# A change to a kernel

A Trainium2 kernel in Tile for eight cores. Each change is traced through the code before it is run; then its result is given, and at the end why.

## The inputs

From the reference program:

~~~python
kernel_name = 'mk_adaln_d1_jaxref_r4_e501ff'
_drawn_inputs = setup_float32
def setup_float32(seed: int=0):
    np.random.seed(seed)
    _w = jnp.asarray
    def _L0_attn_setup():
        import jax, jax.numpy as jnp
        import numpy as np
        N_HEAD = 16
        key = jax.random.key(0)
        k1, k2, k3 = jax.random.split(key, 3)
        B, T, C = (4, 512, 512)
        x = jax.random.normal(k1, (B, T, C), dtype=jnp.float32)
        W_attn = jax.random.normal(k2, (3 * C, C), dtype=jnp.float32) * 0.02
        W_proj = jax.random.normal(k3, (C, C), dtype=jnp.float32) * 0.02
        return {'x': x, 'W_attn': W_attn, 'W_proj': W_proj}
    _L0_attn_in = _L0_attn_setup()
    def _L0_ffn_setup():
        import jax, jax.numpy as jnp
        import numpy as np
        B, P = (32, 64)
        DIMS = [512, 1024, 1024, 512]
        key = jax.random.key(0)
        ks = jax.random.split(key, 7)
        def lin(k, fan_out, fan_in):
            s = 1.0 / np.sqrt(fan_in)
            return jax.random.uniform(k, (fan_out, fan_in), jnp.float32, -s, s)
        return {'classifier_input': jax.random.normal(ks[0], (B, P, DIMS[0]), jnp.float32), 'W1': lin(ks[1], DIMS[1], DIMS[0]), 'b1': jax.random.uniform(ks[2], (DIMS[1],), jnp.float32, -0.02, 0.02), 'W2': lin(ks[3], DIMS[2], DIMS[1]), 'b2': jax.random.uniform(ks[4], (DIMS[2],), jnp.float32, -0.02, 0.02), 'W3': lin(ks[5], DIMS[3], DIMS[2]), 'b3': jax.random.uniform(ks[6], (DIMS[3],), jnp.float32, -0.02, 0.02)}
    _L0_ffn_in = _L0_ffn_setup()
    _L0_c = _w((lambda *s: np.random.randn(*s).astype(np.float32) * 0.05)(8, 512))
    _L0_wmod = _w((lambda *s: np.random.randn(*s).astype(np.float32) * 0.05)(512, 6 * 512) * 512 ** (-0.5))
    _d = {'L0_attn_x': _L0_attn_in['x'], 'L0_attn_W_attn': _L0_attn_in['W_attn'], 'L0_attn_W_proj': _L0_attn_in['W_proj'], 'L0_ffn_W1': _L0_ffn_in['W1'], 'L0_ffn_b1': _L0_ffn_in['b1'], 'L0_ffn_W2': _L0_ffn_in['W2'], 'L0_ffn_b2': _L0_ffn_in['b2'], 'L0_ffn_W3': _L0_ffn_in['W3'], 'L0_ffn_b3': _L0_ffn_in['b3'], 'L0_c': _L0_c, 'L0_wmod': _L0_wmod}
    _x0 = _d['L0_attn_x']
    _d['L0_attn_x'] = jax.random.normal(jax.random.fold_in(jax.random.key(0), 1), (8, 512, 512), dtype=_x0.dtype)
    del _x0
    return _d
def setup_float32(seed=0):
    import zlib
    import numpy as np
    out = dict(_drawn_inputs(seed))
    spreads = {}
    factors = {'L0_attn_W_attn': 8.0,
     'L0_attn_W_proj': 8.0,
     'L0_ffn_W1': 10.56,
     'L0_ffn_b1': 64.0,
     'L0_ffn_b2': 64.0,
     'L0_ffn_b3': 63.723,
     'L0_ffn_W2': 2.973}
    for name, (base, spread) in spreads.items():
        noise = np.random.default_rng([zlib.crc32(name.encode()), seed]).standard_normal(out[name].shape)
        drawn = base * np.exp(spread * noise) if base else spread * noise
        out[name] = jnp.asarray(drawn.astype(out[name].dtype))
    for name, factor in factors.items():
        out[name] = (out[name] * factor).astype(out[name].dtype)
    return out
def setup_inputs():
    return {k: jnp.asarray(v).astype(jnp.bfloat16) for k, v in setup_float32(0).items()}
~~~

## The kernel

This version passes the check below. Lines that stand in the diff are not repeated here, as marked.

~~~python
import concourse.bass as bass
import concourse.tile as tile
from concourse import mybir
from concourse.libnrt import PhysicalAddress, TRN2_NUM_CORES_PER_NODE
from concourse.replica_groups import (
    get_dma_mask_from_physical,
    logical_to_physical_core_id,
)
F32 = mybir.dt.float32
BF16 = mybir.dt.bfloat16
ALU = mybir.AluOpType
ACT = mybir.ActivationFunctionType
AX = mybir.AxisListType
ENG = mybir.EngineType
P = 128
# ... lines 16 to 26 stand in the diff
    phys0 = logical_to_physical_core_id(mine - rank, node)
    me = logical_to_physical_core_id(mine, node)
    target = PhysicalAddress.from_phys(phys0, node_id=node)
    mask = get_dma_mask_from_physical(me, phys0)
    return rank, target.pnc, target.rid, mask
def kernel(tc, ins, outs):
    nc = tc.nc
    x = ins["L0_attn_x"][0]
    c = ins["L0_c"]
    wat, wpr = ins["L0_attn_W_attn"], ins["L0_attn_W_proj"]
    w1, w2, w3 = ins["L0_ffn_W1"], ins["L0_ffn_W2"], ins["L0_ffn_W3"]
    b1, b2, b3 = ins["L0_ffn_b1"], ins["L0_ffn_b2"], ins["L0_ffn_b3"]
    wmod = ins["L0_wmod"]
    out = outs[0]
    V, S, G, T = nc.vector, nc.scalar, nc.gpsimd, nc.tensor
    from contextlib import ExitStack
# ... lines 43 to 68 stand in the diff
        nc.sync.dma_start(out=b_sb[16:20, :], in_=b3.rearrange("(k p) -> k p", p=P))
        nc.sync.dma_start(out=wm[:, :, 1024:3072], in_=wmr[:, :, 1024:3072])
        nc.sync.dma_start_transpose(out=wpT[:], in_=wpr[:, :])
        for f in range(2):
            nc.sync.dma_start_transpose(
                out=w1T[:, :, f * 512:(f + 1) * 512], in_=w1[f * 512:(f + 1) * 512, :])
        for f in range(4):
            nc.sync.dma_start_transpose(
                out=w2T[:, :, f * 256:(f + 1) * 256], in_=w2[f * 256:(f + 1) * 256, :])
        for f in range(2):
            nc.sync.dma_start_transpose(
                out=w3T[:, :, f * 256:(f + 1) * 256], in_=w3[f * 256:(f + 1) * 256, :])
        ident = cp.tile([P, P], BF16, name="ident")
# ... lines 82 to 87 stand in the diff
        V.memset(ones[:], 1.0)
        M = []
        for i in range(4):
# ... lines 91 to 116 stand in the diff
            for j in range(j0, j1):
                for k in range(4):
                    T.matmul(mp[:, j - j0, :], lhsT=wm[:, k, j * P:(j + 1) * P],
                             rhs=sc[:, :, k], start=(k == 0), stop=(k == 3))
            V.tensor_reduce(out=md[:, j0:j1], in_=mp[:], axis=AX.X, op=ALU.add)
        def layernorm(src, dst, w):
            n = len(src)
            st = wk.tile([P, n, 6], F32, name="st" + w)
            mv = wk.tile([P, n, 2], F32, name="mv" + w)
# ... lines 126 to 135 stand in the diff
        xn = cp.tile([P, 4, 512], BF16, name="xn")
        for i in (0, 2):
            layernorm([x_sb[:, i, :], x_sb[:, i + 1, :]], [xn[:, i, :], xn[:, i + 1, :]], "1")
        mod_cols(0, 8)
        V.tensor_scalar(out=md[:, 4:8], in0=md[:, 4:8], scalar1=1.0, scalar2=None, op0=ALU.add)
        h1T = cp.tile([P, 4, 512], BF16, name="h1T")
        for ct in range(4):
            tp = ps.tile([P, 512], BF16, name="tp", tag="s")
            for i in range(4):
                T.transpose(tp[:, i * P:(i + 1) * P], xn[:, i, ct * P:(ct + 1) * P], ident[:])
            if ct % 2:
                S.activation(h1T[:, ct, :], tp[:], ACT.Identity, bias=md[:, ct:ct + 1], scale=md[:, 4 + ct:5 + ct])
# ... lines 148 to 154 stand in the diff
        maskT = cp.tile([P, P], BF16, name="maskT")
        G.memset(maskT[:], 0.0)
        G.affine_select(out=maskT[:], in_=maskT[:], compare_op=ALU.is_ge, fill=-1e30,
                        base=0, pattern=[[1, P]], channel_multiplier=-1)
        sel4 = cp.tile([P, 4], BF16, name="sel4")
        G.memset(sel4[:], 0.0)
        for r in range(4):
            G.affine_select(out=sel4[:], in_=sel4[:], compare_op=ALU.not_equal, fill=-1.0,
                            base=-32 * r, pattern=[[-1, 4]], channel_multiplier=1)
        sel = cp.tile([P, 4, P], BF16, name="sel")
        G.tensor_copy(out=sel[:], in_=sel4[:, :, None].to_broadcast([P, 4, P]))
# ... lines 166 to 363 stand in the diff
                    total = 0
                    for r in range(1, 8):
                        src = logical_to_physical_core_id((arm.logical % TRN2_NUM_CORES_PER_NODE) + r, arm.pa.node_id)
                        me = logical_to_physical_core_id(arm.logical % TRN2_NUM_CORES_PER_NODE, arm.pa.node_id)
                        total += get_dma_mask_from_physical(src, me).bit_count()
# ... lines 369 to 374 stand in the diff
~~~

## The check

Each version is built for the chip and then run in the instruction-level simulator with its race detector on. The run must end, and the outputs must be finite and agree with the reference within bounds. A version can fail by a data race, a semaphore race, a deadlock, NaN or inf, wrong values, a read of memory that it has not written, or a refusal by the build. The simulator fills memory that was never written with NaN and refuses most reads of bytes that still belong to an earlier tile. Tile gives a tile its slot at its first write; tiles of one tag take their slots in the order in which the code first writes them, while other ready work may be reordered; a deadlock over slots is found when the kernel is built.

## Change 1, to the kernel above

~~~diff
--- before.py
+++ after.py
@@ -16,11 +16,70 @@
 BATCH = ("core_a", "core_b", "hbm")
 NG = {0: 4, 1: 2, 2: 1, 3: 1}
 SCALE = float(32.0 ** -0.5)
+SBANKS = 5
+ORDER = (3, 2, 1, 0)
+SPLIT = ((0, 1), (2, 3))
+LEAD = 90
+TAIL = (-20, -20, -20, -20)
 def input_shard_spec():
     return {
         "L0_attn_x": (BATCH, None, None),
         "L0_c": (BATCH, None),
     }
+class Plan:
+    CROSS, SAME = 0.2, 0.1
+    def __init__(self, slots):
+        self.free = {k: [0.0] * n for k, n in slots.items()}
+        self.left, self.jobs, self.log = [], [], []
+    def add(self, name, prio, cost, run, deps=(), mode=None, take=(), give=(), after=0.0):
+        job = dict(name=name, prio=prio, cost=cost, run=run, deps=[d for d in deps if d], mode=mode,
+                   take=list(take), give=list(give), after=after, end=None, eng=None)
+        self.left.append(job)
+        return job
+    def start(self, job, eng, busy, mode):
+        t = max(busy[eng], job["after"])
+        for d in job["deps"]:
+            if d["end"] is None:
+                return None
+            lag = 0.0 if eng == d["eng"] == "PE" else self.SAME if eng == d["eng"] else self.CROSS
+            t = max(t, d["end"] + lag)
+        for pool in set(job["take"]):
+            n = job["take"].count(pool)
+            have = sorted(self.free[pool])
+            if len(have) < n:
+                return None
+            t = max(t, have[n - 1] + self.CROSS)
+        if eng == "PE" and job["mode"] != mode:
+            t = max(t, busy[eng] + 0.11)
+        return t
+    def trace(self):
+        busy, mode = {"PE": 0.0, "ACT": 0.0, "DVE": 0.0, "POOL": 0.0}, None
+        while self.left:
+            ready = []
+            for job in self.left:
+                best = None
+                for eng, cost in job["cost"].items():
+                    t = self.start(job, eng, busy, mode)
+                    if t is not None and (best is None or t + cost < best[0] + job["cost"][best[1]]):
+                        best = (t, eng)
+                if best:
+                    ready.append((best[0], best[1], job))
+            t0, eng, _ = min(ready, key=lambda r: (r[0], r[2]["prio"]))
+            t, eng, job = min((r for r in ready if r[1] == eng and r[0] <= t0 + 0.15),
+                              key=lambda r: (r[2]["prio"], r[0]))
+            self.left.remove(job)
+            for pool in job["take"]:
+                self.free[pool].sort()
+                self.free[pool].pop(0)
+            if eng == "PE":
+                mode = job["mode"]
+            job["eng"], job["end"] = eng, t + job["cost"][eng]
+            busy[eng] = job["end"]
+            for pool in job["give"]:
+                self.free[pool].append(job["end"])
+            self.log.append((t, job["end"], eng, job["name"]))
+            job["run"](eng)
+        return max(busy.values())
 def rank0_route(arm):
     node, rank = arm.pa.node_id, arm.logical % 8
     mine = arm.logical % TRN2_NUM_CORES_PER_NODE
@@ -43,26 +102,25 @@
     with ExitStack() as ctx:
         cp = ctx.enter_context(tc.sbuf_pool(name="const", bufs=1))
         wk = ctx.enter_context(tc.sbuf_pool(name="work", bufs=2))
-        ps = ctx.enter_context(tc.psum_pool(name="ps", bufs=5))
-        po = ctx.enter_context(tc.psum_pool(name="po", bufs=1))
-        pg = ctx.enter_context(tc.psum_pool(name="pg", bufs=2))
+        ps = ctx.enter_context(tc.psum_pool(name="ps", bufs=SBANKS))
+        pg = ctx.enter_context(tc.psum_pool(name="pg", bufs=8 - SBANKS))
         S.preload_act_table_set("natural_log_exp_and_others")
-        c_sb = cp.tile([4, P], BF16, name="c_sb")
-        nc.sync.dma_start(out=c_sb[:], in_=c[0, :].rearrange("(k p) -> k p", p=P))
         x_sb = cp.tile([P, 4, 512], BF16, name="x_sb")
+        c_sb = cp.tile([P, 4], BF16, name="c_sb")
+        S.dma_start(out=c_sb[:], in_=c[0, :].rearrange("(k p) -> p k", p=P))
         for i in range(4):
             nc.sync.dma_start(out=x_sb[:, i, :], in_=x[i * P:(i + 1) * P, :])
         wm = cp.tile([P, 4, 3072], BF16, name="wm")
         wmr = wmod.rearrange("(k p) j -> p k j", p=P)
-        nc.sync.dma_start(out=wm[:, :, 0:1024], in_=wmr[:, :, 0:1024])
+        for j in (0, 512):
+            nc.sync.dma_start(out=wm[:, :, j:j + 512], in_=wmr[:, :, j:j + 512])
         waT = cp.tile([P, 4, 1536], BF16, name="waT")
         wpT = cp.tile([P, 4, 512], BF16, name="wpT")
         w1T = cp.tile([P, 4, 1024], BF16, name="w1T")
         w2T = cp.tile([P, 8, 1024], BF16, name="w2T")
         w3T = cp.tile([P, 8, 512], BF16, name="w3T")
-        for f in range(3):
-            nc.sync.dma_start_transpose(
-                out=waT[:, :, f * 512:(f + 1) * 512], in_=wat[f * 512:(f + 1) * 512, :])
+        for f0, f1 in ((0, 256), (512, 768), (1024, 1536), (256, 512), (768, 1024)):
+            nc.sync.dma_start_transpose(out=waT[:, :, f0:f1], in_=wat[f0:f1, :])
         b_sb = cp.tile([20, P], BF16, name="b_sb")
         nc.sync.dma_start(out=b_sb[0:8, :], in_=b1.rearrange("(k p) -> k p", p=P))
         nc.sync.dma_start(out=b_sb[8:16, :], in_=b2.rearrange("(k p) -> k p", p=P))
@@ -82,6 +140,15 @@
         G.memset(ident[:], 0.0)
         G.affine_select(out=ident[:], in_=ident[:], compare_op=ALU.not_equal, fill=1.0,
                         base=0, pattern=[[-1, P]], channel_multiplier=1)
+        zero = cp.tile([P, 512], BF16, name="zero")
+        V.memset(zero[:], 0.0)
+        warm = ps.tile([P, 512], F32, name="warm", tag="s")
+        for k in range(20):
+            T.matmul(warm[:], lhsT=zero[:, 0:P], rhs=zero[:], start=True, stop=True)
+        eps = cp.tile([P, 1], F32, name="eps")
+        V.memset(eps[:], 1e-5)
+        one = cp.tile([P, 1], F32, name="one")
+        V.memset(one[:], 1.0)
         mhalf = cp.tile([P, 4], F32, name="mhalf")
         G.memset(mhalf[:], -0.5)
         ones = cp.tile([P, P], BF16, name="ones")
@@ -91,26 +158,19 @@
             m = cp.tile([P, P], BF16, name=f"M{i}")
             V.memset(m[:], 0.0)
             M.append(m)
-        cc2 = wk.tile([4, 2, P], F32, name="cc2")
-        V.tensor_scalar(out=cc2[:, 0, :], in0=c_sb[:], scalar1=0.0, scalar2=None, op0=ALU.min)
-        V.tensor_scalar(out=cc2[:, 1, :], in0=c_sb[:], scalar1=0.0, scalar2=-2.0, op0=ALU.max, op1=ALU.mult)
-        V.tensor_tensor(out=cc2[:, 1, :], in0=cc2[:, 1, :], in1=c_sb[:], op=ALU.add)
-        ce = wk.tile([4, 2, P], F32, name="ce")
-        S.activation(ce[:], cc2[:], ACT.Exp)
-        th = wk.tile([4, P], F32, name="th")
-        V.tensor_scalar(out=th[:], in0=ce[:, 1, :], scalar1=1.0, scalar2=None, op0=ALU.add)
-        V.reciprocal(out=th[:], in_=th[:])
-        V.tensor_tensor(out=th[:], in0=th[:], in1=ce[:, 0, :], op=ALU.mult)
+        ca = wk.tile([P, 4], F32, name="ca")
+        S.activation(ca[:], c_sb[:], ACT.Abs)
+        S.activation(ca[:], ca[:], ACT.Exp, scale=-1.0)
+        S.activation(ca[:], ca[:], ACT.Ln, bias=one[:])
+        th = wk.tile([P, 4], F32, name="th")
+        V.scalar_tensor_tensor(out=th[:], in0=c_sb[:], scalar=0.0, in1=ca[:], op0=ALU.min, op1=ALU.subtract)
+        S.activation(th[:], th[:], ACT.Exp)
         V.tensor_tensor(out=th[:], in0=th[:], in1=c_sb[:], op=ALU.mult)
-        scp = pg.tile([P, 3, 4], BF16, name="scp", tag="g")
+        sc = cp.tile([P, 3, 4], BF16, name="sc")
         for q in range(3):
-            part = wk.tile([4, P], BF16, name="part", bufs=3)
-            V.tensor_copy(out=part[:], in_=th[:])
-            T.transpose(scp[:, q, :], part[:], ident[0:4, 0:4])
+            V.tensor_copy(out=sc[:, q, :], in_=th[:])
             if q < 2:
-                V.tensor_tensor(out=th[:], in0=th[:], in1=part[:], op=ALU.subtract)
-        sc = cp.tile([P, 3, 4], BF16, name="sc")
-        V.tensor_copy(out=sc[:], in_=scp[:])
+                V.tensor_tensor(out=th[:], in0=th[:], in1=sc[:, q, :], op=ALU.subtract)
         md = cp.tile([P, 24], F32, name="md")
         def mod_cols(j0, j1):
             mp = pg.tile([P, j1 - j0, 3], F32, name="mp", tag="g")
@@ -126,10 +186,9 @@
             for k in range(n):
                 V.bn_stats(out=st[:, k, :], in_=src[k])
                 V.bn_aggr(out=mv[:, k, :], in_=st[:, k, :])
-            ve = wk.tile([P, n], F32, name="ve" + w)
-            V.tensor_scalar(out=ve[:], in0=mv[:, :, 1], scalar1=1e-5, scalar2=None, op0=ALU.add)
             rs = wk.tile([P, n], F32, name="rs" + w)
-            G.tensor_tensor(out=rs[:], in0=ve[:], in1=mhalf[:, 0:n], op=ALU.pow)
+            S.activation(rs[:], mv[:, :, 1], ACT.Ln, bias=eps[:])
+            S.activation(rs[:], rs[:], ACT.Exp, scale=-0.5)
             for k in range(n):
                 V.tensor_scalar(out=dst[k], in0=src[k], scalar1=mv[:, k, 0:1], scalar2=rs[:, k:k + 1],
                                 op0=ALU.subtract, op1=ALU.mult)
@@ -148,7 +207,7 @@
             else:
                 V.tensor_scalar(out=h1T[:, ct, :], in0=tp[:], scalar1=md[:, 4 + ct:5 + ct],
                                 scalar2=md[:, ct:ct + 1], op0=ALU.mult, op1=ALU.add)
-        maskn = cp.tile([P, P], F32, name="maskn")
+        maskn = cp.tile([P, P], BF16, name="maskn")
         G.memset(maskn[:], 0.0)
         G.affine_select(out=maskn[:], in_=maskn[:], compare_op=ALU.is_ge, fill=-1e30,
                         base=0, pattern=[[-1, P]], channel_multiplier=1)
@@ -166,198 +225,285 @@
         QT = cp.tile([P, 4, 512], BF16, name="QT")
         KT = cp.tile([P, 4, 512], BF16, name="KT")
         vsb = cp.tile([P, 4, 512], BF16, name="vsb")
-        def qk(g):
-            for ft, dst in ((g, QT), (4 + g, KT)):
-                qp = pg.tile([P, 512], F32, name="qp", tag="g")
+        plan = Plan({"s": SBANKS, "g": 8 - SBANKS})
+        add = plan.add
+        def cols(n):
+            return n / 1950.0
+        def copy(dst, src):
+            def run(eng):
+                if eng == "ACT":
+                    S.activation(dst, src[0], ACT.Copy)
+                else:
+                    V.tensor_copy(out=dst, in_=src[0])
+            return run
+        EVAC = {"ACT": 0.5, "DVE": 0.62}
+        def qk(g, prio):
+            out = []
+            for ft, dst, after in ((g, QT, 2.7 * (g > 1)), (4 + g, KT, 3.9 * (g > 1))):
+                qp = []
+                def mm(eng, ft=ft, qp=qp):
+                    qp.append(pg.tile([P, 512], F32, name="qp", tag="g")[:])
+                    for ct in range(4):
+                        T.matmul(qp[0], lhsT=waT[:, ct, ft * P:(ft + 1) * P], rhs=h1T[:, ct, :],
+                                 start=(ct == 0), stop=(ct == 3))
+                m = add(f"qk{ft}", prio, {"PE": cols(2048)}, mm, take="g", after=after)
+                out.append(add(f"qke{ft}", prio, EVAC, copy(dst[:, g, :], qp), [m], give="g"))
+            return out
+        def vproj(i, prio):
+            vp = []
+            def mm(eng):
+                vp.append(pg.tile([P, 512], F32, name="vp", tag="g")[:])
                 for ct in range(4):
-                    T.matmul(qp[:], lhsT=waT[:, ct, ft * P:(ft + 1) * P], rhs=h1T[:, ct, :],
+                    T.matmul(vp[0], lhsT=h1T[:, ct, i * P:(i + 1) * P], rhs=waT[:, ct, 1024:1536],
                              start=(ct == 0), stop=(ct == 3))
-                S.activation(dst[:, g, :], qp[:], ACT.Copy)
-        def vproj(i):
-            vp = pg.tile([P, 512], F32, name="vp", tag="g")
-            for ct in range(4):
-                T.matmul(vp[:], lhsT=h1T[:, ct, i * P:(i + 1) * P], rhs=waT[:, ct, 1024:1536],
-                         start=(ct == 0), stop=(ct == 3))
-            S.activation(vsb[:, i, :], vp[:], ACT.Copy)
+            m = add(f"v{i}", prio, {"PE": cols(2048)}, mm, take="g", after=1.5)
+            return add(f"ve{i}", prio, EVAC, copy(vsb[:, i, :], vp), [m], give="g")
         gb_sb = cp.tile([P, 3, 512], BF16, name="gb_sb")
-        wpS = cp.tile([P, 4, 512], BF16, name="wpS")
-        w3S = cp.tile([P, 8, 512], BF16, name="w3S")
-        w1S = cp.tile([P, 4, 1024], BF16, name="w1S")
         bT = cp.tile([P, 20], F32, name="bT")
         b1T = cp.tile([P, 8], F32, name="b1T")
-        def fold_gates():
-            bp = pg.tile([P, 20], BF16, name="bp", tag="g")
-            T.transpose(bp[:], b_sb[:], ident[0:20, 0:20])
-            V.tensor_copy(out=bT[:], in_=bp[:])
-            mod_cols(8, 24)
-            V.tensor_scalar(out=md[:, 16:20], in0=md[:, 16:20], scalar1=1.0, scalar2=None, op0=ALU.add)
-            gate = cp.tile([P, 12], F32, name="gate")
-            for o, j in ((0, 8), (4, 20)):
-                ab = wk.tile([P, 4], F32, name="ab")
-                V.tensor_scalar(out=ab[:], in0=md[:, j:j + 4], scalar1=-1.0, scalar2=0.25, op0=ALU.mult, op1=ALU.max)
-                V.tensor_tensor(out=ab[:], in0=ab[:], in1=md[:, j:j + 4], op=ALU.max)
-                sg = wk.tile([P, 4], F32, name="sg")
-                V.tensor_scalar(out=sg[:], in0=md[:, j:j + 4], scalar1=0.0, scalar2=2.0, op0=ALU.is_ge, op1=ALU.mult)
-                V.scalar_tensor_tensor(out=gate[:, o:o + 4], in0=sg[:], scalar=-1.0, in1=ab[:], op0=ALU.add, op1=ALU.mult)
-            V.tensor_tensor(out=gate[:, 8:12], in0=gate[:, 4:8], in1=bT[:, 16:20], op=ALU.mult)
+        gate = cp.tile([P, 12], F32, name="gate")
+        def folds(prio):
+            reduced = []
+            for half in (0, 1):
+                j0, mp = 8 + 8 * half, []
+                def mm(eng, j0=j0, mp=mp):
+                    mp.append(pg.tile([P, 8, 3], F32, name="mp", tag="g"))
+                    for j in range(8):
+                        for k in range(4):
+                            T.matmul(mp[0][:, j, :], lhsT=wm[:, k, (j0 + j) * P:(j0 + j + 1) * P],
+                                     rhs=sc[:, :, k], start=(k == 0), stop=(k == 3))
+                def red(eng, j0=j0, mp=mp):
+                    V.tensor_reduce(out=md[:, j0:j0 + 8], in_=mp[0][:], axis=AX.X, op=ALU.add)
+                m = add(f"mod{half}", prio, {"PE": 0.9}, mm, take="g", after=11.4)
+                reduced.append(add(f"modr{half}", prio, {"DVE": 0.1}, red, [m], give="g"))
+            bp = []
+            def biasT(eng):
+                bp.append(pg.tile([P, 20], BF16, name="bp", tag="g"))
+                T.transpose(bp[0][:], b_sb[:], ident[0:20, 0:20])
+            bt = add("bt", prio, {"PE": 0.05}, biasT, take="g", after=5.5)
+            bt = add("btc", prio, {"DVE": 0.1}, lambda eng: V.tensor_copy(out=bT[:], in_=bp[0][:]), [bt], give="g")
+            def gates(eng):
+                md2 = md[:, 8:24].rearrange("p (a b) -> p a b", b=4)[:, 0:4:3, :]
+                ab = wk.tile([P, 2, 4], F32, name="ab")
+                sg = wk.tile([P, 2, 4], F32, name="sg")
+                V.tensor_scalar(out=ab[:], in0=md2, scalar1=-1.0, scalar2=0.25, op0=ALU.mult, op1=ALU.max)
+                V.tensor_scalar(out=sg[:], in0=md2, scalar1=0.0, scalar2=2.0, op0=ALU.is_ge, op1=ALU.mult)
+                V.tensor_tensor(out=ab[:], in0=ab[:], in1=md2, op=ALU.max)
+                V.tensor_scalar(out=md[:, 16:20], in0=md[:, 16:20], scalar1=1.0, scalar2=None, op0=ALU.add)
+                V.scalar_tensor_tensor(out=gate[:, 0:8].rearrange("p (a b) -> p a b", b=4), in0=sg[:], scalar=-1.0,
+                                       in1=ab[:], op0=ALU.add, op1=ALU.mult)
+                V.tensor_tensor(out=gate[:, 8:12], in0=gate[:, 4:8], in1=bT[:, 16:20], op=ALU.mult)
+            gt = add("gates", prio, {"DVE": 0.85}, gates, reduced + [bt])
+            rows = []
             for q in range(3):
-                gp = pg.tile([P, 512], F32, name="gp", tag="g")
-                for ct in range(4):
-                    dg = wk.tile([P, P], BF16, name="dg", bufs=4)
-                    G.tensor_scalar(out=dg[:], in0=ident[:], scalar1=gate[:, q * 4 + ct:q * 4 + ct + 1], scalar2=None, op0=ALU.mult)
-                    T.matmul(gp[:, ct * P:(ct + 1) * P], lhsT=ones[:], rhs=dg[:], start=True, stop=True)
-                S.activation(gb_sb[:, q, :], gp[:], ACT.Copy)
-                if q == 0:
-                    G.tensor_tensor(out=wpS[:], in0=wpT[:], in1=gb_sb[:, 0:1, :].to_broadcast([P, 4, 512]), op=ALU.mult)
-        def fold_w1():
-            for ct in range(4):
-                V.tensor_scalar(out=w1S[:, ct, :], in0=w1T[:, ct, :], scalar1=md[:, 16 + ct:17 + ct], scalar2=None, op0=ALU.mult)
-            sbr = wk.tile([P, 4], BF16, name="sbr")
-            V.tensor_copy(out=sbr[:], in_=md[:, 12:16])
-            b1p = pg.tile([P, 8], F32, name="b1p", tag="g")
-            for ft in range(8):
-                for ct in range(4):
-                    T.matmul(b1p[:, ft:ft + 1], lhsT=w1T[:, ct, ft * P:(ft + 1) * P], rhs=sbr[:, ct:ct + 1],
-                             start=(ct == 0), stop=(ct == 3))
-            V.tensor_tensor(out=b1T[:], in0=b1p[:], in1=bT[:, 0:8], op=ALU.add)
-        def fold_w3():
-            for hh in range(2):
-                G.tensor_tensor(out=w3S[:, hh * 4:hh * 4 + 4, :], in0=w3T[:, hh * 4:hh * 4 + 4, :],
-                                in1=gb_sb[:, 1:2, :].to_broadcast([P, 4, 512]), op=ALU.mult)
+                dgs, gp = [], []
+                def diag(eng, q=q, dgs=dgs):
+                    for ct in range(4):
+                        dg = wk.tile([P, P], BF16, name="dg", bufs=12)
+                        V.tensor_scalar(out=dg[:], in0=ident[:], scalar1=gate[:, q * 4 + ct:q * 4 + ct + 1],
+                                        scalar2=None, op0=ALU.mult)
+                        dgs.append(dg)
+                def spread(eng, dgs=dgs, gp=gp):
+                    gp.append(pg.tile([P, 512], F32, name="gp", tag="g")[:])
+                    for ct in range(4):
+                        T.matmul(gp[0][:, ct * P:(ct + 1) * P], lhsT=ones[:], rhs=dgs[ct][:], start=True, stop=True)
+                d = add(f"diag{q}", prio + q, {"DVE": 0.65}, diag, [gt])
+                m = add(f"gp{q}", prio + q, {"PE": cols(512)}, spread, [d], take="g")
+                rows.append(add(f"gpe{q}", prio + q, EVAC, copy(gb_sb[:, q, :], gp), [m], give="g"))
+            wps = [add(f"wp{c}", prio + 1, {"DVE": 0.35}, lambda eng, c=c: V.tensor_tensor(
+                out=wpT[:, c, :], in0=wpT[:, c, :], in1=gb_sb[:, 0, :], op=ALU.mult), [rows[0]], after=13.5)
+                for c in range(4)]
+            b1p, sbr = [], wk.tile([P, 4], BF16, name="sbr")
+            def b1mm(eng):
+                b1p.append(pg.tile([P, 8], F32, name="b1p", tag="g"))
+                for ft in range(8):
+                    for ct in range(4):
+                        T.matmul(b1p[0][:, ft:ft + 1], lhsT=w1T[:, ct, ft * P:(ft + 1) * P], rhs=sbr[:, ct:ct + 1],
+                                 start=(ct == 0), stop=(ct == 3))
+            sb = add("sbr", prio + 1, {"DVE": 0.08}, lambda eng: V.tensor_copy(out=sbr[:], in_=md[:, 12:16]), reduced)
+            m = add("b1mm", prio + 2, {"PE": 0.9}, b1mm, [sb], take="g", after=17.5)
+            b1 = add("b1", prio + 2, {"DVE": 0.1}, lambda eng: V.tensor_tensor(
+                out=b1T[:], in0=b1p[0][:], in1=bT[:, 0:8], op=ALU.add), [m, bt], give="g")
+            w1s = [add(f"w1{c}", prio + 3, {"DVE": 0.41}, lambda eng, c=c: V.tensor_scalar(
+                out=w1T[:, c, :], in0=w1T[:, c, :], scalar1=md[:, 16 + c:17 + c], scalar2=None, op0=ALU.mult),
+                [gt, m]) for c in range(4)]
+            w3s = [add(f"w3{c}", prio + 3, {"POOL": 2.05}, lambda eng, c=c: G.tensor_tensor(
+                out=w3T[:, 2 * c:2 * c + 2, :], in0=w3T[:, 2 * c:2 * c + 2, :],
+                in1=gb_sb[:, 1:2, :].to_broadcast([P, 2, 512]), op=ALU.mult), [rows[1]], after=31.0) for c in range(4)]
+            return wps, rows, w1s + [b1], w3s
         aT = [cp.tile([P, 4, P], BF16, name=f"aT{i}") for i in range(4)]
-        def att_scores(i, g0):
-            ng = NG[i]
-            tiles = [ps.tile([P, ng, (i + 1) * P], F32, name="sq", tag="s") for r in range(4)]
-            for gi in range(ng):
+        def attention(i, g0, prio, qkdeps, vdeps):
+            ng, n = NG[i], i + 1
+            w = ng * n * P
+            name = f"{i}{g0}"
+            sq, mp, mT, sk, PT = {}, [], [], [], []
+            def scores(rs):
+                def run(eng):
+                    for r in rs:
+                        sq[r] = ps.tile([P, ng, n * P], F32, name="sq", tag="s")
+                    for r in rs:
+                        T.matmul(sq[r][:, :, i * P:n * P], lhsT=ident[:], rhs=maskn[:, None, :].to_broadcast([P, ng, P]),
+                                 start=True, stop=False, skip_group_check=True)
+                    for gi in range(ng):
+                        for r in rs:
+                            pr = slice(32 * r, 32 * r + 32)
+                            T.matmul(sq[r][:, gi, :], lhsT=QT[pr, g0 + gi, i * P:n * P], rhs=KT[pr, g0 + gi, 0:n * P],
+                                     start=False, stop=(gi == ng - 1), skip_group_check=True)
+                return run
+            mx = []
+            for rs in SPLIT:
+                m = add(f"S{name}.{rs[0]}", prio - LEAD, {"PE": len(rs) * cols(ng * P) + cols(w) + 0.11}, scores(rs), qkdeps,
+                        mode=32, take="s" * len(rs))
+                for r in rs:
+                    mx.append(add(f"mx{name}.{r}", prio - LEAD, {"DVE": w / 960.0 + 0.065}, lambda eng, r=r: V.tensor_reduce(
+                        out=M[i][:, 32 * r + g0:32 * r + g0 + ng], in_=sq[r][:], axis=AX.X, op=ALU.max), [m], give="s"))
+            def maxT(eng):
+                mp.append(ps.tile([P, P], BF16, name="mtp", tag="s"))
+                T.transpose(mp[0][:], M[i][:], ident[:])
+            def maxcopy(eng):
+                mT.append(wk.tile([P, P], BF16, name="mT", bufs=3))
+                V.tensor_copy(out=mT[0][:], in_=mp[0][:])
+            m = add(f"mtp{name}", prio, {"PE": 0.07}, maxT, mx, take="s")
+            mt = add(f"mT{name}", prio - 1, {"DVE": 0.14}, maxcopy, [m], give="s")
+            def probs(eng):
                 for r in range(4):
-                    pr = slice(32 * r, 32 * r + 32)
-                    T.matmul(tiles[r][:, gi, :], lhsT=QT[pr, g0 + gi, i * P:(i + 1) * P],
-                             rhs=KT[pr, g0 + gi, 0:(i + 1) * P], start=True, stop=True)
-            for r in range(4):
-                dgb = tiles[r][:, :, i * P:(i + 1) * P]
-                V.tensor_tensor(out=dgb, in0=dgb, in1=maskn[:, None, :].to_broadcast([P, ng, P]), op=ALU.add)
-                V.tensor_reduce(out=M[i][:, 32 * r + g0:32 * r + g0 + ng], in_=tiles[r][:], axis=AX.X, op=ALU.max)
-            mp = ps.tile([P, P], BF16, name="mtp", tag="s")
-            T.transpose(mp[:], M[i][:], ident[:])
-            mT = wk.tile([P, P], BF16, name="mT", bufs=3)
-            V.tensor_copy(out=mT[:], in_=mp[:])
-            return mT
-        def att_probs(i, g0, mT):
-            ng, n = NG[i], i + 1
-            tiles = [ps.tile([P, ng, n, P], F32, name="sk", tag="s") for r in range(4)]
-            for r in range(4):
-                T.matmul(tiles[r][:, :, i, :], lhsT=ident[:], rhs=maskT[:, None, :].to_broadcast([P, ng, P]),
-                         start=True, stop=False, skip_group_check=True)
-            for gi in range(ng):
-                for j in range(n):
+                    sk.append(ps.tile([P, ng, n, P], F32, name="sk", tag="s"))
+                for r in range(4):
+                    T.matmul(sk[r][:, :, i, :], lhsT=ident[:], rhs=maskT[:, None, :].to_broadcast([P, ng, P]),
+                             start=True, stop=False, skip_group_check=True)
+                for gi in range(ng):
+                    for j in range(n):
+                        for r in range(4):
+                            pr = slice(32 * r, 32 * r + 32)
+                            T.matmul(sk[r][:, gi, j, :], lhsT=KT[pr, g0 + gi, j * P:(j + 1) * P],
+                                     rhs=QT[pr, g0 + gi, i * P:n * P], start=False, stop=False, skip_group_check=True)
+                for gi in range(ng):
                     for r in range(4):
                         pr = slice(32 * r, 32 * r + 32)
-                        T.matmul(tiles[r][:, gi, j, :], lhsT=KT[pr, g0 + gi, j * P:(j + 1) * P],
-                                 rhs=QT[pr, g0 + gi, i * P:(i + 1) * P],
-                                 start=False, stop=False, skip_group_check=True)
-            for gi in range(ng):
-                for r in range(4):
-                    pr = slice(32 * r, 32 * r + 32)
-                    T.matmul(tiles[r][:, gi, :, :], lhsT=sel[pr, g0 + gi, :],
-                             rhs=mT[pr, None, :].to_broadcast([32, n, P]),
-                             start=False, stop=(gi == ng - 1), skip_group_check=True)
-            PT = wk.tile([P, 4, ng, n, P], BF16, name="PT", bufs=3)
-            for r in range(4):
-                S.activation(PT[:, r], tiles[r][:], ACT.Exp, scale=SCALE)
-            return PT
-        def att_out(i, g0, PT):
-            ng, n = NG[i], i + 1
+                        T.matmul(sk[r][:, gi, :, :], lhsT=sel[pr, g0 + gi, :], rhs=mT[0][pr, None, :].to_broadcast([32, n, P]),
+                                 start=False, stop=(gi == ng - 1), skip_group_check=True)
+                PT.append(wk.tile([P, 4, ng, n, P], BF16, name="PT", bufs=3))
+            m = add(f"ST{name}", prio, {"PE": 4 * cols(ng * P) + 2 * cols(w) + 0.15}, probs, [mt], mode=32, take="ssss")
+            ex = [add(f"ex{name}.{r}", prio, {"ACT": w / 1200.0 + 0.06}, lambda eng, r=r: S.activation(
+                PT[0][:, r], sk[r][:], ACT.Exp, scale=SCALE), [m], give="s") for r in range(4)]
             nsub = min(ng, 2)
+            done = []
             for s0 in range(0, ng, nsub):
-                av = po.tile([P, 2, nsub, P], F32, name="av", tag="o")
-                for kind in (1, 0):
-                    for gi in range(nsub):
-                        for j in range(n):
-                            for r in range(4):
-                                h = (g0 + s0 + gi) * 4 + r
-                                lhsT = ones[:, 0:32] if kind else vsb[:, j, h * 32:(h + 1) * 32]
-                                T.matmul(av[32 * r:32 * r + 32, kind, gi, :], lhsT=lhsT,
-                                         rhs=PT[:, r, s0 + gi, j, :], start=(j == 0), stop=(j == n - 1))
-                rec = wk.tile([P, nsub, P], F32, name="rec")
-                S.activation(rec[:], av[:, 1], ACT.Ln)
-                S.activation(rec[:], rec[:], ACT.Exp, scale=-1.0)
-                V.tensor_tensor(out=aT[i][:, g0 + s0:g0 + s0 + nsub, :], in0=av[:, 0], in1=rec[:], op=ALU.mult)
-        x1b = [None] * 4
-        xt = [None] * 4
+                av, rec = [], []
+                def outs(eng, s0=s0, av=av):
+                    av.append(pg.tile([P, 2, nsub, P], F32, name="av", tag="g"))
+                    for kind in (1, 0):
+                        for gi in range(nsub):
+                            for j in range(n):
+                                for r in range(4):
+                                    h = (g0 + s0 + gi) * 4 + r
+                                    lhsT = ones[:, 0:32] if kind else vsb[:, j, h * 32:(h + 1) * 32]
+                                    T.matmul(av[0][32 * r:32 * r + 32, kind, gi, :], lhsT=lhsT,
+                                             rhs=PT[0][:, r, s0 + gi, j, :], start=(j == 0), stop=(j == n - 1))
+                def logden(eng, av=av, rec=rec):
+                    rec.append(wk.tile([P, nsub, P], F32, name="rec", bufs=3))
+                    S.activation(rec[0][:], av[0][:, 1], ACT.Ln)
+                m = add(f"AV{name}.{s0}", prio, {"PE": 2 * nsub * n * (cols(P) + 0.004) + 0.05}, outs, ex + vdeps, mode="col", take="g")
+                ln = add(f"ln{name}", prio - 1, {"ACT": 0.06 + nsub * 0.107}, logden, [m])
+                er = add(f"er{name}", prio - 1, {"ACT": 0.1 + nsub * 0.107}, lambda eng, rec=rec: S.activation(
+                    rec[0][:], rec[0][:], ACT.Exp, scale=-1.0), [ln])
+                done.append(add(f"mu{name}", prio, {"DVE": 0.07 + nsub * 0.134}, lambda eng, s0=s0, av=av, rec=rec: V.tensor_tensor(
+                    out=aT[i][:, g0 + s0:g0 + s0 + nsub, :], in0=av[0][:, 0], in1=rec[0][:], op=ALU.mult), [er], give="g"))
+            return done
         res = cp.tile([P, 4, 512], BF16, name="res")
-        land = cp.tile([P, 8, 4, 512], BF16, name="land")
-        def post(i):
-            yp = pg.tile([P, 512], F32, name="yp", tag="g")
-            for ct in range(4):
-                T.matmul(yp[:], lhsT=aT[i][:, ct, :], rhs=wpS[:, ct, :], start=(ct == 0), stop=(ct == 3))
-            x1 = wk.tile([P, 512], BF16, name="x1")
-            V.tensor_tensor(out=x1[:], in0=yp[:], in1=x_sb[:, i, :], op=ALU.add)
+        land = cp.tile([P, 7, 4, 512], BF16, name="land")
+        def ffn(i, prio, heads, wps, rows, w1s, w3s):
+            yp, tp2, op = [], [], []
+            x1 = cp.tile([P, 512], BF16, name=f"x1{i}")
             xb = cp.tile([P, 512], F32, name=f"x1b{i}")
-            G.tensor_tensor(out=xb[:], in0=x1[:], in1=gb_sb[:, 2, :], op=ALU.add)
-            x1b[i] = xb
-            xn2 = wk.tile([P, 512], BF16, name="xn2")
-            layernorm([x1[:]], [xn2[:]], "2")
-            tp2 = pg.tile([P, 4, P], BF16, name="tp2", tag="g")
-            for ct in range(4):
-                T.transpose(tp2[:, ct, :], xn2[:, ct * P:(ct + 1) * P], ident[:])
-            h2 = wk.tile([P, 4, P], BF16, name="h2")
-            S.activation(h2[:], tp2[:], ACT.Copy)
-            xt[i] = h2
-        def relu(k, dst, src, bias):
-            if k % 2:
-                V.tensor_scalar(out=dst, in0=src, scalar1=bias, scalar2=0.0, op0=ALU.add, op1=ALU.max)
-            else:
-                S.activation(dst, src, ACT.Relu, bias=bias)
-        def ffn(i):
-            g1 = wk.tile([P, 8, P], BF16, name="g1")
-            g2 = wk.tile([P, 8, P], BF16, name="g2")
-            def part(w, nk, src, dst, bt, b0, f0):
-                fp = pg.tile([P, 4, P], F32, name="fp", tag="g")
-                for f in range(4):
-                    for ct in range(nk):
-                        T.matmul(fp[:, f, :], lhsT=w[:, ct, (f0 + f) * P:(f0 + f + 1) * P], rhs=src[:, ct, :],
-                                 start=(ct == 0), stop=(ct == nk - 1))
-                for f in range(4):
-                    relu(f, dst[:, f0 + f, :], fp[:, f, :], bt[:, b0 + f0 + f:b0 + f0 + f + 1])
-            def last():
-                op = pg.tile([P, 512], F32, name="op", tag="g")
-                for ct in range(8):
-                    T.matmul(op[:], lhsT=g2[:, ct, :], rhs=w3S[:, ct, :], start=(ct == 0), stop=(ct == 7))
-                V.tensor_tensor(out=res[:, i, :], in0=op[:], in1=x1b[i][:], op=ALU.add)
-            return [lambda f0=f0: part(w1S, 4, xt[i], g1, b1T, 0, f0) for f0 in (0, 4)] + \
-                   [lambda f0=f0: part(w2T, 8, g1, g2, bT, 8, f0) for f0 in (0, 4)] + [last]
-        steps = [(i, g0) for i in (3, 2, 1, 0) for g0 in range(0, 4, NG[i])]
-        todo = {0: [lambda: qk(1), fold_gates], 1: [lambda: qk(2)], 2: [lambda: qk(3), fold_w1], 3: [fold_w3]}
-        qk(0)
-        mts = {steps[0]: att_scores(*steps[0])}
-        for i in range(4):
-            vproj(i)
-        pend = []
-        for n, st in enumerate(steps):
-            for job in todo.get(n, []):
-                job()
-            PT = att_probs(*st, mts[st])
-            if n + 1 < len(steps):
-                mts[steps[n + 1]] = att_scores(*steps[n + 1])
-            att_out(*st, PT)
-            if st[1] + NG[st[0]] == 4:
-                post(st[0])
-                pend.append((st[0], ffn(st[0])))
-            left = len([s for s in steps if s[0] == st[0] and s[1] > st[1]])
-            for i, parts in pend:
-                if i != st[0]:
-                    k = -(-len(parts) // (left + 1))
-                    for _ in range(k):
-                        parts.pop(0)()
-        for i, parts in pend:
-            for pt in parts:
-                pt()
+            st = wk.tile([P, 6], F32, name="st2", bufs=4)
+            mv = wk.tile([P, 2], F32, name="mv2", bufs=4)
+            ve = wk.tile([P, 1], F32, name="ve2", bufs=4)
+            rs = wk.tile([P, 1], F32, name="rs2", bufs=4)
+            xn2 = wk.tile([P, 512], BF16, name="xn2", bufs=4)
+            h2 = wk.tile([P, 4, P], BF16, name="h2", bufs=4)
+            g1 = wk.tile([P, 8, P], BF16, name="g1", bufs=4)
+            g2 = wk.tile([P, 8, P], BF16, name="g2", bufs=4)
+            def proj(eng):
+                yp.append(pg.tile([P, 512], F32, name="yp", tag="g")[:])
+                for ct in range(4):
+                    T.matmul(yp[0], lhsT=aT[i][:, ct, :], rhs=wpT[:, ct, :], start=(ct == 0), stop=(ct == 3))
+            def stats(eng):
+                V.bn_stats(out=st[:], in_=x1[:])
+                V.bn_aggr(out=mv[:], in_=st[:])
+                V.tensor_scalar(out=ve[:], in0=mv[:, 1:2], scalar1=1e-5, scalar2=None, op0=ALU.add)
+            def flip(eng):
+                tp2.append(pg.tile([P, 4, P], BF16, name="tp2", tag="g")[:])
+                for ct in range(4):
+                    T.transpose(tp2[0][:, ct, :], xn2[:, ct * P:(ct + 1) * P], ident[:])
+            m = add(f"pj{i}", prio, {"PE": cols(2048)}, proj, heads + wps, take="g")
+            m = add(f"x1{i}", prio, {"DVE": 0.62}, lambda eng: V.tensor_tensor(
+                out=x1[:], in0=yp[0], in1=x_sb[:, i, :], op=ALU.add), [m], give="g")
+            bs = add(f"bs{i}", prio, {"DVE": 1.0}, stats, [m])
+            pw = add(f"pw{i}", prio, {"POOL": 0.6}, lambda eng: G.tensor_tensor(
+                out=rs[:], in0=ve[:], in1=mhalf[:, 0:1], op=ALU.pow), [bs])
+            xbj = add(f"xb{i}", prio + 5, {"POOL": 1.15}, lambda eng: G.tensor_tensor(
+                out=xb[:], in0=x1[:], in1=gb_sb[:, 2, :], op=ALU.add), [m, rows[2], pw])
+            m = add(f"xn{i}", prio, {"DVE": 0.34}, lambda eng: V.tensor_scalar(
+                out=xn2[:], in0=x1[:], scalar1=mv[:, 0:1], scalar2=rs[:], op0=ALU.subtract, op1=ALU.mult), [pw])
+            m = add(f"tp{i}", prio, {"PE": cols(512)}, flip, [m], take="g")
+            ins_ = [add(f"h2{i}", prio, EVAC, copy(h2[:], tp2), [m], give="g")] + w1s
+            for l, (w, nk, src, dst, bt, b0, after) in enumerate(((w1T, 4, h2, g1, b1T, 0, 0.0), (w2T, 8, g1, g2, bT, 8, 25.6))):
+                outs_ = []
+                for f0 in (0, 4):
+                    fp = []
+                    ms = []
+                    for f in range(4):
+                        def mm(eng, f=f, f0=f0, fp=fp, w=w, nk=nk, src=src):
+                            if not fp:
+                                fp.append(pg.tile([P, 4, P], F32, name="fp", tag="g"))
+                            for ct in range(nk):
+                                T.matmul(fp[0][:, f, :], lhsT=w[:, ct, (f0 + f) * P:(f0 + f + 1) * P], rhs=src[:, ct, :],
+                                         start=(ct == 0), stop=(ct == nk - 1))
+                        ms.append(add(f"f{l + 1}{i}.{f0 + f}", prio + 1 + l + f0 / 10 - f / 100, {"PE": nk * cols(P)}, mm, ins_ + ms[-1:],
+                                      take="" if ms else "g", after=after))
+                    def relus(eng, f0=f0, fp=fp, dst=dst, bt=bt, b0=b0):
+                        for f in range(4):
+                            d, sr = dst[:, f0 + f, :], fp[0][:, f, :]
+                            bias = bt[:, b0 + f0 + f:b0 + f0 + f + 1]
+                            if eng == "DVE":
+                                V.tensor_scalar(out=d, in0=sr, scalar1=bias, scalar2=0.0, op0=ALU.add, op1=ALU.max)
+                            else:
+                                S.activation(d, sr, ACT.Relu, bias=bias)
+                    outs_.append(add(f"r{l + 1}{i}.{f0}", prio + 1 + l + f0 / 10, {"DVE": 0.82, "ACT": 1.02}, relus, ms, give="g"))
+                ins_ = outs_
+            ms = []
+            for c in range(0, 8, 2):
+                def mm(eng, c=c):
+                    if not c:
+                        op.append(pg.tile([P, 512], F32, name="op", tag="g")[:])
+                    for ct in (c, c + 1):
+                        T.matmul(op[0], lhsT=g2[:, ct, :], rhs=w3T[:, ct, :], start=(ct == 0), stop=(ct == 7))
+                ms.append(add(f"f3{i}.{c}", prio + 3, {"PE": cols(1024)}, mm, ins_ + w3s + ms[-1:], take="" if ms else "g"))
+            return add(f"res{i}", prio + 3, {"DVE": 0.62}, lambda eng: V.tensor_tensor(
+                out=res[:, i, :], in0=op[0], in1=xb[:], op=ALU.add), [ms[-1], xbj], give="g")
+        qks, vs = {}, []
+        for g in range(4):
+            qks[g] = qk(g, 100 * g - 30)
+            if g == 0:
+                vs = [vproj(i, 50) for i in range(4)]
+        wps, rows, w1s, w3s = folds(260)
+        prio = 100
+        for k, i in enumerate(ORDER):
+            heads = []
+            for g0 in range(0, 4, NG[i]):
+                deps = [d for g in range(g0, g0 + NG[i]) for d in qks[g]]
+                heads += attention(i, g0, prio, deps, vs)
+                prio += 100
+            ffn(i, prio + TAIL[k], heads, wps, rows, w1s, w3s)
+        with tc.manual_schedule(engines={ENG.PE, ENG.Activation, ENG.DVE}):
+            PLAN_END = plan.trace()
         with tc.collective(replica_groups=[list(range(8))], shared_outs=[land[:]], sems=4) as cc:
             for arm in tc.SwitchCoreId([ENG.Pool, ENG.SP]):
                 rank, pnc, rid, mask = rank0_route(arm)
                 if rank:
                     for i in range(4):
-                        cc.remote_dma(land[:, rank, i, :], res[:, i, :], remote_sem=cc.sems[i],
+                        cc.remote_dma(land[:, rank - 1, i, :], res[:, i, :], remote_sem=cc.sems[i],
                                       pid=pnc, routing_id=rid, dma_engine_mask=mask)
                 else:
                     cc.wait_entry_barrier(synchronizes=[land[:]])
@@ -369,6 +515,6 @@
                     for i in range(4):
                         nc.sync.dma_start(out=out[0, i * P:(i + 1) * P, :], in_=res[:, i, :])
                     for i in range(4):
-                        cc.wait_inc(cc.sems[i], total, acquire=[land[:, 1:8, i, :]])
+                        cc.wait_inc(cc.sems[i], total, acquire=[land[:, :, i, :]])
                         nc.sync.dma_start(
-                            out=out[1:8, i * P:(i + 1) * P, :].rearrange("b p o -> p b o"), in_=land[:, 1:8, i, :])
+                            out=out[1:8, i * P:(i + 1) * P, :].rearrange("b p o -> p b o"), in_=land[:, :, i, :])
~~~

### Trace

1. Hunks in order.
- Constants and a `Plan` class: a list scheduler run in Python at build time, with counters "s" (5) and "g" (3).
- Pools: `po` goes; `ps` has 5 banks and `pg` 3.
- Loads: `c_sb` becomes [P, 4] on the ACT queue; `wm` 0:1024 is split in two; `waT` arrives in five pieces.
- New `zero`, `warm`, `eps`, `one`.
- silu is rewritten with Abs, Exp, Ln; `sc` is formed without transposes.
- The layernorm's pow becomes Ln and Exp.
- `maskn` becomes BF16.
- Attention, folds and FFN become jobs; `wpT`, `w1T`, `w3T` are scaled in place.
- `land` shrinks to seven rows, indexed `rank - 1`.

2. PSUM. 5 + 3 = 8 banks. Widest tiles: `sq` for i=3 is 1·512 fp32 = 2048 bytes; i=1 is 2·256; i=0 is 4·128; `av` is 2·2·128·4 = 2048. Each fits one bank.

3. `c_sb`. The old `sc[p,q,k]` held c[k·128+p], through a transpose of [4, P]. The new `"(k p) -> p k"` puts c[k·128+p] at [p, k]. The last source dim steps 128 elements, which the Trainium skill's DMA page prices as one descriptor per element: 512 in all, well under 65,535 per engine. It is not a transpose, so it does not form a second crossbar stream beside SP's.

4. silu. `ca` = ln(1 + exp(-|c|)); `th` = min(c,0) - ca; its exp is sigmoid(c). For c = -2: ca = 0.127, th = -2.127, exp = 0.119, correct. `one` and `eps` are memset before use. The three BF16 pieces subtract `sc[:, q, :]` for q = 0, 1, as before.

5. `waT` pieces 0:256, 512:768, 1024:1536, 256:512, 768:1024 cover 0:1536 without overlap. Row counts are multiples of 16.

6. `warm`: 20 matmuls read `zero`, memset on the line above. Nothing reads `warm`, so its slot frees after the last write. Layernorm: exp(-0.5·ln(var + 1e-5)) is the same quantity; `mhalf` still serves `pw`.

7. Do the scores lose data because only the diagonal block has `start=True`? For i=3, r=0 the mask writes columns 384:512 with start, clearing the bank's bits and setting them on 384:512. The QK matmul writes 0:512 with start=False: 0:384 have clear bits and are overwritten, 384:512 accumulate onto the mask. The PSUM page states exactly that rule. For i=1, the mask covers columns 128:256 of both gi in one matmul; gi=0 then writes 0:256, and gi=1 writes its own 256. No second start occurs in that bank. The DVE add of the mask is therefore replaced exactly; -1e30 rounds in BF16 but still masks.

8. Do different row tiles meet in one bank? Row tile 32r writes only `sq[r]`, its own bank. The mask uses all 128 rows, so it leaves no disjoint rows on which the following K=32 matmul could overlap it. The `sk` tiles have the same assignment.

9. `M[i]` is shared by the steps of one i. A later `mx` may fill columns 32r+1 before the transpose for g0=0. `sel` holds -1 only at partition 32r+g, so extra columns contribute zero times a finite number; unfilled ones are memset 0.

10. In-place folds. `w1T`: `b1mm` reads the unscaled weights, and the `w1` jobs list `m` (b1mm) and `gt` as deps, so they are traced after it; `f1` lists `w1s`. `wpT`: `proj` depends on `wps`, which covers c = 0..3. `w3T`: the Pool jobs cover 2c:2c+2 for c = 0..3, and each `f3` depends on them. No instruction sees a half-scaled tile, and Tile orders the engines by these accesses.

11. `gates`: md[:, 8:24] as four blocks of 4, taken 0:4:3, gives 8:12 and 20:24, landing in gate 0:4 and 4:8. Blocks 16:20 gain 1.0 after the reductions and before `w1s`. `sbr` takes 12:16, which nothing alters.

12. Late-bound lists and closures. `fp`, `op`, `gp`, `PT`, `mT`, `rec` are appended in the job that first writes them, and readers depend on that job. Loop variables are passed as defaults. The f chain through `ms[-1:]` makes f=0 first, and f=0 alone takes "g".

13. PSUM slots. A job is traced only if `len(have) >= n`, and a slot returns only when its last reader has been traced, for example `mx`, `mT`, `ex`, `mu`, `relus`, `res`. So the emitted order is a serial order in which every PSUM slot is free in time. `ln` reads `av` before `mu` gives it back. The release of `op`, in `res`, waits for `xbj`, which needs `rows[2]`; those rows carry priority 262, far ahead of the FFN's late jobs.

14. SBUF slots, which `Plan` does not count. `dg`: 12 for 12. `rec`: live no longer than its `av`, of which at most 3 exist, for 3 buffers. FFN tiles: 4 for 4 calls. `PT` and `mT`: 3 each. Could a fourth `mT` be copied before the first `probs`? `probs` wants four "s" slots while scores of later steps want two, and the earliest start wins unless within 0.15. When PE is busy, starts coincide and priority decides: `probs` 100 beats the next scores at 110. When PE idles, scores may slip ahead by a step or more. Three buffers cover two steps of slip; the exact order needs the whole cost table run, so this stays a possibility without a shown cycle.

15. SBUF space: `wpS`, `w1S`, `w3S` (4 + 8 + 8 KiB) and 4 KiB of `land` go. About 12 KiB of extra FFN buffers and a few KiB besides arrive. Net down.

16. `land`: ranks 1..7 write rows 0..6; the output `out[1:8]` takes rows 0..6 in order. The acquired range equals the range read. Semaphores and counts are untouched.

17. Weighing. The riskiest new access is the accumulating QK write over a bank started only on its diagonal; the `start=True` mask issued first for each `r` closes it through the cleared bits. The remaining doubt is the three-deep `mT` and `PT` under the planned order, a possible deadlock not demonstrated. The forecast is that the version passes.

Verdict before the run: it passes the check (chance of passing: 73 in 100).

### Result

The version deadlocked.

~~~text
concourse.bass_interp.DeadlockException: Deadlock detected!
Tile mT_783 (needed by I-784, InstTensorCopy from kernel.py::365) is waiting for a slot of tag 'mT' (without tag= or offset=, a tile's tag is its name) of pool 'work' (bufs=3); all of that tag's slots are held by mT_579, mT_741, mT_771.
Tile sq_787 (needed by I-789, InstMatmult from kernel.py::345) is waiting for a slot of tag 's' of pool 'ps' (bufs=5); all of that tag's slots are held by mtp_774, sq_762, sq_777, sq_778, sq_786.
If the tiles on a line above must be live at the same time, raise bufs= for their tag or give some of them another tag.
Core 0, ins I-785, InstTensorReduce from kernel.py::358 deadlocked waiting for instruction I-784, InstTensorCopy from kernel.py::365 to start in instruction I-785
Core 0, ins I-790, InstMatmult from kernel.py::350 deadlocked waiting for instruction I-789, InstMatmult from kernel.py::345 to start in instruction I-790
Core 0, ins I-791, InstMatmult from kernel.py::350 deadlocked waiting for instruction I-790, InstMatmult from kernel.py::350 to start in instruction I-791
Core 0, ins I-791, InstMatmult from kernel.py::350 deadlocked waiting for instruction I-789, InstMatmult from kernel.py::345 to start in instruction I-791
Core 0, ins I-792, InstTensorReduce from kernel.py::358 deadlocked waiting for instruction I-785, InstTensorReduce from kernel.py::358 to start in instruction I-792
Core 0, ins I-793, InstTensorReduce from kernel.py::358 deadlocked waiting for instruction I-792, InstTensorReduce from kernel.py::358 to start in instruction I-793
Core 0, ins I-796, InstMatmult from kernel.py::345 deadlocked waiting for instruction I-789, InstMatmult from kernel.py::345 to start in instruction I-796
Core 0, ins I-796, InstMatmult from kernel.py::345 deadlocked waiting for instruction I-791, InstMatmult from kernel.py::350 to start in instruction I-796
[cut]
~~~

## Trying a fix

Step 14 names this fault: `Plan` does not count `mT`. Copy I-784 needs mT_783 while mT_579, mT_741 and mT_771 hold all three buffers; I-785 stands behind it, and sq_787 is then short of a bank. `Plan` can count `mT` and, likewise, `PT`; a larger `bufs=` would only suit one order.

~~~diff
--- before.py
+++ after.py
@@ -226,5 +226,5 @@
         KT = cp.tile([P, 4, 512], BF16, name="KT")
         vsb = cp.tile([P, 4, 512], BF16, name="vsb")
-        plan = Plan({"s": SBANKS, "g": 8 - SBANKS})
+        plan = Plan({"s": SBANKS, "g": 8 - SBANKS, "m": 3, "p": 3})
         add = plan.add
         def cols(n):
@@ -364,5 +364,5 @@
                 mT.append(wk.tile([P, P], BF16, name="mT", bufs=3))
                 V.tensor_copy(out=mT[0][:], in_=mp[0][:])
-            m = add(f"mtp{name}", prio, {"PE": 0.07}, maxT, mx, take="s")
+            m = add(f"mtp{name}", prio, {"PE": 0.07}, maxT, mx, take="sm")
             mt = add(f"mT{name}", prio - 1, {"DVE": 0.14}, maxcopy, [m], give="s")
             def probs(eng):
@@ -384,5 +384,5 @@
                                  start=False, stop=(gi == ng - 1), skip_group_check=True)
                 PT.append(wk.tile([P, 4, ng, n, P], BF16, name="PT", bufs=3))
-            m = add(f"ST{name}", prio, {"PE": 4 * cols(ng * P) + 2 * cols(w) + 0.15}, probs, [mt], mode=32, take="ssss")
+            m = add(f"ST{name}", prio, {"PE": 4 * cols(ng * P) + 2 * cols(w) + 0.15}, probs, [mt], mode=32, take="ssssp", give="m")
             ex = [add(f"ex{name}.{r}", prio, {"ACT": w / 1200.0 + 0.06}, lambda eng, r=r: S.activation(
                 PT[0][:, r], sk[r][:], ACT.Exp, scale=SCALE), [m], give="s") for r in range(4)]
@@ -404,5 +404,6 @@
                     rec.append(wk.tile([P, nsub, P], F32, name="rec", bufs=3))
                     S.activation(rec[0][:], av[0][:, 1], ACT.Ln)
-                m = add(f"AV{name}.{s0}", prio, {"PE": 2 * nsub * n * (cols(P) + 0.004) + 0.05}, outs, ex + vdeps, mode="col", take="g")
+                m = add(f"AV{name}.{s0}", prio, {"PE": 2 * nsub * n * (cols(P) + 0.004) + 0.05}, outs, ex + vdeps + [m], mode="col", take="g",
+                        give="p" if s0 + nsub == ng else "")
                 ln = add(f"ln{name}", prio - 1, {"ACT": 0.06 + nsub * 0.107}, logden, [m])
                 er = add(f"er{name}", prio - 1, {"ACT": 0.1 + nsub * 0.107}, lambda eng, rec=rec: S.activation(
~~~

A fourth `mtp` is now traced only after a `probs` has read its `mT`, and a fourth `probs` only after a last `outs` has read its `PT`. Taking "m" with the bank at `mtp` keeps a transpose from holding a bank while it lacks a buffer. SBUF does not grow. The order changes, so an empty `ready` or a hidden race or value fault remains the risk; neither is seen in the printed code. Chance of passing: 77 in 100.

The patched version passed the check.

The run confirms that the deadlock is gone and no second fault shows, though the patched version was not run on a chip. It cures the fault. The "p" count was not tested alone. The patch gives up some run-ahead: "m" is held from `mtp`, "p" from `probs`, before either buffer's first write. "a larger `bufs=` would only suit one order" is false: eleven steps make eleven `mT`, so `bufs=11` suits every order.

## Why change 1 failed

The rule that decides is that `manual_schedule` keeps PE, ACT and DVE in traced order, so a tile's first write must not wait for a slot whose last reader stands, through those engine orders and the other slots, behind that same write. It comes from the code and the message. Here I-784 holds DVE, the reductions behind it free no bank, and I-789, which lacks a bank, holds PE. That the `probs` which would free an `mT` stand behind I-789 on PE is inferred from the planner, since the printed part of the message does not list them. Before the change, the loop called `att_scores` for the next step only after `att_probs` of the current step, so in traced order each `mT` had its last reader before the next `mT` was written.

On a chip. The build stops while the instructions are being ordered, so no program exists and nothing reaches a chip.

On a chip. The build stops while the instructions are being ordered, so no program exists and nothing reaches a chip.

The trace in hindsight. Step 14 named the right tile but assumed that "Three buffers cover two steps of slip". No line bounded the slip: the deps of `S…` are `qkdeps` alone, and `take` and `give` never named `mT`. Scores need two free slots and `probs` four of five, so a new score job fits where `probs` does not. The scheduler picks the earliest start first, and priority counts only within 0.15, so `prio` 100 against 110 protects nothing while fewer than four "s" slots are free. With eleven steps and three buffers the missing bound was visible; the exact step of failure would need the cost table run by hand.

Step 13's serial order holds for PSUM alone. Step 12 is slightly wrong about `PT`: it is appended in `probs`, but first written in the `ex` jobs. These depend on `probs`, so its conclusion stands. Step 17 then weighed the open risk of step 14 too lightly. The patched version supplies the bound through the counters "m" and "p".

To carry over. When a build-time planner fixes the order of engines, list every pool tag that its jobs allocate and check that each is counted in the planner, bounded to its `bufs` by a dependency on the last reader of an earlier tile, tied to a counted tile that lives at least as long and has no more slots than the tag has buffers (as `rec` is to `av`, 3 for 3), or given as many buffers as it has tiles.
